# A change to a kernel

A Trainium2 kernel in raw Bass. Each change is traced through the code before it is run; then its result is given, and at the end why.

## The inputs

The reference program's inputs, by name, type and shape:

~~~text
x: float32 [6250, 64]
src: int32 [206250]
dst: int32 [206250]
edge_attr_64: float32 [206250, 64]
L0_gnn_u: float32 [16, 32]
L0_gnn_W1: float32 [128, 128]
L0_gnn_b1: float32 [128]
L0_gnn_W2: float32 [128, 128]
L0_gnn_b2: float32 [128]
L0_gnn_Wa: float32 [128, 224]
L0_gnn_ba: float32 [128]
L0_gnn_Wb: float32 [64, 128]
L0_gnn_bb: float32 [64]
~~~

## The kernel

This version passes the check below. Parts that the changes do not touch are left out, as marked.

~~~python
import concourse.bass as bass
from concourse import mybir
from contextlib import ExitStack
N, E, D, H, DU = 6250, 206250, 64, 128, 32
P = 128
TILE = 128
TPG = 4
GE = TILE * TPG
RING = 8
NG = -(-E // GE)
NT = NG * TPG
PAIRS = -(-NG // 2)
WIN = 64
GPP = 4
RB = -(-N // (P * 2)) * 2
NROWS = P * RB
RU = -(-N // P)
# ... lines 18 to 24 stand in the diff
NACC = 3
ZLEAD = 4
# ... lines 27 to 33 stand in the diff
def chunk_rows(c0, c1):
    return RCH * c0, min(RCH * c1, RB)
def kept_rows(c0, c1):
    return RCH * c0, min(RCH * c1, RU)
LAST_SORTED = 386
NBIN = RU
LO = P
BA = 7
CAP = 4
OVER = 60
PLACES = NBIN * CAP
HEAD = P - OVER
PW = 2 * P
# ... lines 47 to 57 stand in the diff
UNIT_RING, SPARE = 3, 3
TAIL_LAG, TAIL_LEAD = 5, 1
# ... lines 60 to 64 left out
BINNED = [g for g in range(NG) if is_sorted(g)]
PLAIN_NO = {g: n for n, g in enumerate(PLAIN)}
BINNED_NO = {g: n for n, g in enumerate(BINNED)}
NH = len(BINNED)
NV = NH // 2
BLOCKS = [BINNED[k:k + BLOCK] for k in range(0, NH, BLOCK)]
# ... lines 71 to 83 left out
    table, used, n = {}, [0] * NSETS, 0
# ... lines 85 to 96 left out
def unit_steps():
    at = {}
# ... lines 99 to 105 left out
    for q in range(UNITS):
        s = firsts[-1] + (q if q < alone else alone + (q - alone) // 2)
        at.setdefault(s, []).append((len(BLOCKS) - 1, q))
# ... lines 109 to 116 stand in the diff
LOADS_AT = {}
for at, units in sorted(UNITS_AT.items()):
    for k, q in units:
# ... lines 120 to 129 left out
    return sum(len(u) for at, u in UNITS_AT.items() if at <= s)
def arrived(m):
    parts = {n: unit_bins(q)[1] for (_, q), n in UNIT_NO.items()}
    return sum(parts[n] for n in users(m))
# ... lines 134 to 140 stand in the diff
    ACT = mybir.ActivationFunctionType
    AX = mybir.AxisListType
    ds = bass.ds
    table = nc.dram_tensor("p_table", (NROWS, H), f32, kind="Internal").ap()
    sums = [nc.dram_tensor(f"sums{k}", (NROWS, C), f32, kind="Internal").ap() for k in range(NSETS)]
    rows_src = nc.dram_tensor("rows_src", (P * GPP, GE), u16, kind="Internal").ap()
    rows_dst = nc.dram_tensor("rows_dst", (P, GPP * GE), u8, kind="Internal").ap()
    slots = nc.dram_tensor("slots", (NH, PLACES, TPG * W), f32, kind="Internal").ap()
    ctx = ExitStack()
    with ctx:
        def sb(name, shape, dt):
            return ctx.enter_context(nc.sbuf_tensor(name, shape, dt))
        def sem(name):
            return ctx.enter_context(nc.semaphore(name))
        x_sb = sb("x_sb", [P, RB, D], f32)
        h_sb = sb("h_sb", [P, RB, D], f32)
# ... lines 157 to 162 left out
        RW = GPP * GE
# ... lines 164 to 167 left out
        SQ = RB * D
        regA = sb("regA", [P, max(2 * RW + SQ, o3)], f32)
        src_ri = regA[:, 0:RW].bitcast(i32).rearrange("p (b e) -> p b e", e=GE)
        dst_ri = regA[:, RW:2 * RW].bitcast(i32).rearrange("p (b e) -> p b e", e=GE)
        sq = regA[:, 2 * RW:2 * RW + SQ].rearrange("p (r f) -> p r f", f=D)
# ... lines 173 to 175 left out
        X = regA[:, o2:o3].rearrange("p (s t f) -> p s t f", s=GRING, f=H)
        SA = regA[:, 0:NACC * NSETS * KC].rearrange("p (s k c) -> p s k c", s=NACC, k=NSETS)
        regB = sb("regB", [P, max(RB * H, NBIN * C)], f32)
        p_sb = regB[:, 0:RB * H].rearrange("p (r f) -> p r f", f=H)
# ... lines 180 to 182 left out
        def parts():
            at = [0]
            def take(width):
                at[0] += width
                assert at[0] <= WC
# ... lines 188 to 198 stand in the diff
        slot_sb = take(4 * TPG * W).rearrange("p (s h t c) -> p s h t c", s=2, h=2, t=TPG)
        BR = take(UNIT_RING * PAIR * TPG * W).rearrange("p (s b t c) -> p s b t c", s=UNIT_RING, b=PAIR, t=TPG)
        oh2 = take(2 * PAIR * TPG * LO).rearrange("p (s b t c) -> p s b t c", s=2, b=PAIR, t=TPG)
        take = parts()
# ... lines 203 to 208 left out
        take = parts()
# ... lines 210 to 213 left out
        zT = take(2 * GE).rearrange("p (s e) -> p s e", s=2)
        binF = sb("binF", [P, NS], f32)
# ... lines 216 to 222 stand in the diff
        toscrap = sb("toscrap", [P, NT], f32)
        base = sb("base", [1, P * GPP], i32)
        L = sb("L", [P, RING, H], f32)
        h1 = sb("h1", [P, 2, GE], f32)
# ... lines 227 to 234 left out
        over = sb("over", [P, 2, 2 * TPG - 1], bf16)
# ... lines 236 to 238 left out
        V = sb("V", [P, 2, W], f32)
# ... lines 240 to 246 left out
        prefix = sb("prefix", [P, P], bf16)
        bins = sb("bins", [P, NBIN], f32)
# ... lines 249 to 259 stand in the diff
        onesf = sb("onesf", [P, P], f32)
        onesb = sb("onesb", [P, P], bf16)
        winrow = sb("winrow", [P, 1], f32)
        oh_row = sb("oh_row", [P, 1], f32)
        scrapc = sb("scrapc", [P, 1], f32)
        epsc = sb("epsc", [P, 1], f32)
        midc = sb("midc", [P, 4], f32)
        w1x = sb("w1x", [P, 2, H], f32)
        w2 = sb("w2", [H, H], f32)
        wax = sb("wax", [P, 2, H], f32)
        waa = sb("waa", [H, H], f32)
# ... lines 271 to 277 stand in the diff
        bbb = sb("bbb", [P, D], f32)
        stat = sb("stat", [P, 5, RB], f32)
        viol = sb("viol", [P, 6], f32)
        mode = sb("mode", [1, 1], i32)
        rc = sb("rc", [P, 2, RCH], f32)
        bank = ctx.enter_context(nc.psum_tensor("bank", [P, 8, 512], f32))
# ... lines 284 to 289 left out
        def psL1(s):
            return bank[:, 2 + s, :]
        def psL2(s):
            return bank[:, 4 + s, :]
        psSum = bank[:, 6:8, 0:2 * W]
        def psSlot(t):
# ... lines 296 to 302 stand in the diff
        dst_cols_in = sem("dst_cols_in")
        base_in = sem("base_in")
        w1_in = sem("w1_in")
# ... lines 306 to 311 stand in the diff
        dve_step = sem("dve_step")
        act_step = sem("act_step")
        ln_centred = sem("ln_centred")
        ln_squared = sem("ln_squared")
        ln_var = sem("ln_var")
        ln_std = sem("ln_std")
        h_ready = sem("h_ready")
        hT_psum = sem("hT_psum")
        hT_ready = sem("hT_ready")
        p_psum = sem("p_psum")
        p_ready = sem("p_ready")
        table_stored = sem("table_stored")
        far_ready = sem("far_ready")
        viol_sum = sem("viol_sum")
        mode_ready = sem("mode_ready")
        src16_ready = sem("src16_ready")
        rows_stored = sem("rows_stored")
        dstR_ready = sem("dstR_ready")
        dst8_ready = sem("dst8_ready")
        srcF_ready = sem("srcF_ready")
        toscrap_ready = sem("toscrap_ready")
        seedable = sem("seedable")
        seeded = sem("seeded")
        xbb_ready = sem("xbb_ready")
        zb_psum = sem("zb_psum")
        biasz_ready = sem("biasz_ready")
        ea_in = [sem(f"ea_in{q}") for q in range(4)]
        win_in = [sem(f"win_in{q}") for q in range(RING)]
# ... lines 340 to 345 left out
        l1_done = sem("l1_done")
        h1_ready = sem("h1_ready")
# ... lines 348 to 377 left out
        unit_done = sem("unit_done")
# ... lines 379 to 391 stand in the diff
        gS_ready = sem("gS_ready")
# ... lines 393 to 403 left out
        def wait(eng, s, value):
            if value > 0:
                eng.wait_ge(s, value)
# ... lines 407 to 414 left out
                eng.wait_ge(slot_done, TPG * (BINNED_NO[g] + 1))
# ... lines 416 to 476 stand in the diff
                            sp.wait_ge(mask_ready, PLAIN_NO[ROW_PAIRS[m - 2][-1]] + 1)
                        r = src_row(s) // 2 * 2
                        sp.dma_start(sB[:, m % 2, :, :].rearrange("p i e -> p (i e)"), rows_src[r:r + 2, :].rearrange("(a i) e -> a (i e)", a=1).broadcast_to([P, 2 * GE])).then_inc(sB_in[m % 2], 16)
# ... lines 480 to 514 left out
            for c in range(NCH + OLAG):
# ... lines 516 to 520 left out
                if c >= OLAG:
                    n = c - OLAG
                    sp.wait_ge(o_ready, n + 1)
                    r0, r1 = kept_rows(n, n + 1)
                    sp.dma_start(out_v[:, r0:r1, :], o_sb[:, r0:r1, :]).then_inc(stored, 16)
# ... lines 526 to 543 stand in the diff
            nc.gpsimd.iota(lows[:, :, :], [[1, PAIR], [NBIN, LO]], base=0, channel_multiplier=0, allow_small_or_imprecise_dtypes=True).then_inc(consts, 1)
            nc.gpsimd.iota(weight[:, :].bitcast(i32), [[0, 1]], base=TOP, channel_multiplier=-(1 << 23)).then_inc(consts, 1)
            pool.wait_ge(consts, CONSTS)
            nc.gpsimd.tensor_scalar(weight25[:, :], weight[:, :], 2.5, None, ALU.mult).then_inc(consts, 1)
            nc.gpsimd.tensor_copy(h2[:, :, :, C], weight[:, :].unsqueeze(2).broadcast_to([P, 2, TPG])).then_inc(consts, 1)
            nc.gpsimd.affine_select(out=ident[:, :], in_=ident[:, :], compare_op=ALU.not_equal, fill=1.0, base=0,
                                    pattern=[[-1, P]], channel_multiplier=1).then_inc(consts, 1)
            nc.gpsimd.affine_select(out=tri[:, :], in_=tri[:, :], compare_op=ALU.is_ge, fill=0.0, base=0,
# ... lines 552 to 595 stand in the diff
            pool.reg_load(nought, zeros[0:1, 0:1].bitcast(i32))
            pool.reg_add(bound, nought, NROWS - 1)
            last_row = pool.alloc_register("last_row")
            pool.reg_add(last_row, nought, NROWS - 1)
            def gather(n):
                s = n % GRING
                wait(pool, gathered[s], 16 * TPG * (n // GRING))
# ... lines 603 to 682 left out
            with pool.If(general == 1):
                pool.wait_ge(rows_stored, 32)
                for s in range(-GLEAD, NG + VLAG):
# ... lines 686 to 733 stand in the diff
                if t == 0:
                    wait(act, slot_out[n % 2], 32 * (n // 2))
                    wait(act, vpre_ready, n - 1)
                nc.scalar.activation(slot_sb[:, n % 2, :, t, :], psSlot(t), ACT.Copy).then_inc(slot_ready, 1)
            def seed(g):
# ... lines 739 to 745 stand in the diff
            for s in range(STEPS):
# ... lines 747 to 753 stand in the diff
                    act.wait_ge(sum_done, n + 1)
# ... lines 755 to 757 left out
                    nc.scalar.activation(scat[:, n % 4, :, :].rearrange("p (a t) c -> p a (t c)", a=2), psSum, ACT.Copy).then_inc(scat_ready, 1)
# ... lines 759 to 797 left out
        def _(dve):
            VE = nc.vector
            count = [0]
            def link(ins):
                count[0] += 1
                ins.then_inc(dve_step, 1)
                dve.wait_ge(dve_step, count[0])
            half = (WIN - 1) / 2
            VE.memset(zeros[:, :], 0.0).then_inc(zeroed, 1)
# ... lines 807 to 867 stand in the diff
                row = over[:, k, 0:TPG].copy()
                return bass.AP(row.tensor, row.offset, [list(row.ap[0]), [1, TPG], [1, TPG - 1]])
# ... lines 870 to 879 left out
            for s in range(-3, STEPS + 1):
# ... lines 881 to 951 left out
                for k, q in UNITS_AT.get(s + 1, ()):
# ... lines 953 to 955 left out
                    wait(dve, unit_done, m - 1)
                    for i in range(nb):
                        made = VE.scalar_tensor_tensor(out=oh2[0:rows, m % 2, i, :, :], in0=loaded(m)[0:rows, i, :, C:W].broadcast_to([rows, TPG, LO]), scalar=-float(b),
# ... lines 959 to 965 stand in the diff
                if c < NCH:
# ... lines 967 to 980 left out
                if c >= 3:
# ... lines 982 to 984 left out
                    VE.tensor_tensor(o_sb[:, r0:r1, :], bank[:, 4 + n % 2, 0:(r1 - r0) * D].rearrange("p (r f) -> p r f", f=D),
                                    x_sb[:, r0:r1, :], ALU.add).then_inc(o_ready, 1)
        @block.tensor
# ... lines 988 to 997 stand in the diff
                        pe.wait_ge(hT_ready, c - 1)
                    r0, r1 = chunk_rows(c, c + 1)
                    for q in range((r1 - r0) // 2):
                        r = r0 + 2 * q
                        last = T.transpose(bank[:, c % 2, q * P:(q + 1) * P], h_sb[:, r:r + 2, :].rearrange("p r f -> p (r f)"), ident[:, :])
                    last.then_inc(hT_psum, 1)
                if c >= 1:
                    n = c - 1
                    pe.wait_ge(hT_ready, n + 1)
                    if n >= 2:
                        pe.wait_ge(p_ready, n - 1)
                    r0, r1 = chunk_rows(n, n + 1)
# ... lines 1010 to 1040 stand in the diff
                elif is_sorted(g):
                    pe.wait_ge(slot_ready, TPG * (BINNED_NO[g] + 1))
            def free_row(s):
                wait(pe, vmask_ready, sum(1 for g in BINNED if closes(g) and g <= s - VBC - 1))
# ... lines 1045 to 1224 left out
~~~

## The check

Each version is built for the chip and then run in the instruction-level simulator with its race detector on. The run must end, and the outputs must be finite and agree with the reference within bounds. A version can fail by a data race, a semaphore race, a deadlock, NaN or inf, wrong values, a read of memory that it has not written, or a refusal by the build. The simulator fills memory that was never written with NaN and refuses most reads of bytes that still belong to an earlier tile. The race detector takes semaphore waits and drains, with what follows from them, as order. Queue order serves between TensorE's matmuls and transposes, except in the row-tile case below; on another engine it does not order a compute instruction's write after an earlier compute instruction's read, whatever the distance. It also counts as data races, when nothing orders them, two engines on one PSUM bank and 32-partition quadrant, reads included; two matmuls from different row tiles of one tiling mode into one bank and quadrant; and two Pool instructions in which different Q7 cores both read or both write the same 16 partitions, the cores being counted from each operand's start partition. A wait on an engine's compute instruction covers its earlier compute instructions. Most reads of SBUF or PSUM bytes last written under another tensor's name are refused, padding included.

## Change 1, to the kernel above

~~~diff
--- before.py
+++ after.py
@@ -18,7 +18,7 @@
 NKEPT = P * RU
 RCH = 4
 NCH = -(-RB // RCH)
-HALVES = [(0, 7), (7, NCH)]
+PIECES = [(0, 4), (4, 8), (8, NCH)]
 C = H + 1
 SCRAP = N
 GRING, GLEAD = 4, 3
@@ -27,7 +27,7 @@
 OLAG = 8
 NSETS = 4
 ZQ = 5
-ZFIRST, ZMID = 9, 2
+ZEARLY, ZFIRST, ZMID = 4, 9, 2
 ZAFTER = (0, 1, 1, 1, 1, 1, 2, 2)
 EPS = 1e-5
 assert ZFIRST + ZMID + sum(ZAFTER) == ZQ * NSETS and NG <= P * GPP and N + P < NROWS and N + WIN <= NROWS
@@ -47,11 +47,17 @@
 W = C + 1
 BLOCK = 32
 QLAG, VPRE, VREAD, VBC, VMASK, VSUM, VLAG = 6, 3, 7, 6, 7, 8, 5
-ODD = 208
+ODD = 196
 NS = ODD * TPG
-NTP = 2 * NS
 PACK = 16
 NPACK = NS // PACK
+WIDE = PACK * BA
+ROUNDS = [[(0, 4), (4, 5)]] + [[(a, a + 4), (a + 4, a + 8)] for a in range(5, 45, 8)] + [[(45, 49)]]
+PARTS = [part for parts in ROUNDS for part in parts]
+EARLY = 3
+DIGITS_AT = (0, PACK * ROUNDS[EARLY][0][0], NS)
+OVER_ROWS = len(PARTS) * (PACK // TPG)
+HOT_DVE = 4
 MAGIC = 12582912.0
 PAIR = 2
 UNITS = -(-NBIN // PAIR)
@@ -109,8 +115,9 @@
     return at
 UNITS_AT = unit_steps()
 STEPS = max(max(UNITS_AT) + TAIL_LEAD + 1, NG + VSUM + 1)
-CONSTS = 17
-DERIVED = 10
+CONSTS = 16
+DERIVED = 6
+MASKED = 7
 TOP = 190 << 23
 XBB_STEP = 200
 UNIT_NO = {kq: n for n, kq in enumerate(kq for s in sorted(UNITS_AT) for kq in UNITS_AT[s])}
@@ -134,7 +141,7 @@
 def unit_bins(q):
     return PAIR * q, min(PAIR, NBIN - PAIR * q)
 assert LO * NBIN == NKEPT >= N and OVER + PLACES == PW and 2 * OVER <= P and NH == 2 * NV and NG + max(VSUM, VLAG) < STEPS and LAST_SORTED <= 2 * ODD
-assert NBIN == BA * BA and PACK * BA <= P and NS % (4 * PACK) == 0 and all(len(units) == 1 for units in UNITS_AT.values() if units[0][0] < len(BLOCKS) - 1)
+assert NBIN == BA * BA and PACK * BA <= P and NS == NPACK * PACK and PARTS[-1][1] == NPACK and 2 * NS <= NT and all(len(units) == 1 for units in UNITS_AT.values() if units[0][0] < len(BLOCKS) - 1)
 def build(nc, x, src_cols, dst_cols, src_rows, dst_rows, ea, u, w1t, b1, w2t, b2, wat, ba, wbt, bb, out):
     f32, bf16, i32, u16, u8 = mybir.dt.float32, mybir.dt.bfloat16, mybir.dt.int32, mybir.dt.uint16, mybir.dt.uint8
     ALU = mybir.AluOpType
@@ -188,11 +195,11 @@
                 return regC[:, at[0] - width:at[0]]
             return take
         take = parts()
-        srcI = take(NTP).bitcast(i32)
+        srcI = take(NT).bitcast(i32)
         quot = take(NS)
-        A1 = take(NS * BA // 2).bitcast(bf16).rearrange("p (a c) -> p a c", c=BA)
-        A2 = take(NS * BA // 2).bitcast(bf16).rearrange("p (a c) -> p a c", c=BA)
-        spill = take(4 * PACK * BA).bitcast(bf16).rearrange("p (s a c) -> p s a c", s=2, a=4)
+        A1 = take(NS * BA // 2).bitcast(bf16).rearrange("p (n c a) -> p n c a", c=BA, a=PACK)
+        A2 = take(NS * BA // 2).bitcast(bf16).rearrange("p (n c a) -> p n c a", c=BA, a=PACK)
+        spill = take(8 * WIDE).bitcast(bf16).rearrange("p (s j c) -> p s j c", s=2, j=2)
         take = parts()
         S = take(4 * GE).rearrange("p (s t e) -> p s t e", s=4, t=TPG)
         perm = take(2 * TPG * PW).rearrange("p (s t c) -> p s t c", s=2, t=TPG)
@@ -216,7 +223,7 @@
         unitF = sb("unitF", [P, NS], f32)
         src16 = sb("src16", [P, GPP, GE], u16)
         dstR = sb("dstR", [P, GPP, GE], bf16)
-        srcF = sb("srcF", [P, NTP], f32)
+        srcF = sb("srcF", [P, NT], f32)
         dst8 = sb("dst8", [P, GPP, GE], u8)
         dB = dstR[:, :, :].rearrange("p b e -> p (b e)").bitcast(u8).rearrange("p (s b e) -> p s b e", s=2, b=GPP)
         sB = src16[:, :, :].rearrange("p (s i) e -> p s i e", s=2)
@@ -249,11 +256,11 @@
         ranks = sb("ranks", [P, CAP], f32)
         overs = sb("overs", [P, OVER], f32)
         lows = sb("lows", [P, PAIR, LO], f32)
-        same = sb("same", [PACK * BA, PACK, BA], f32)
-        group4 = sb("group4", [PACK * BA, PACK // TPG], bf16)
-        full = sb("full", [PACK // TPG, 1], f32)
-        over4 = sb("over4", [PACK // TPG, NPACK], f32)
-        spilt = sb("spilt", [PACK * BA, NPACK], bf16)
+        same = sb("same", [WIDE, 4, BA, PACK], f32)
+        gpad = sb("gpad", [WIDE, 2 * OVER_ROWS - PACK // TPG], bf16)
+        group4 = gpad[:, OVER_ROWS - PACK // TPG:OVER_ROWS]
+        full = sb("full", [OVER_ROWS, 1], f32)
+        over4 = sb("over4", [OVER_ROWS, 2, 4], f32)
         zeros = sb("zeros", [P, NROWS // P // ZQ * C], f32)
         ident = sb("ident", [P, P], f32)
         tri = sb("tri", [P, P], f32)
@@ -271,7 +278,8 @@
         wau = sb("wau", [DU, H], f32)
         wb = sb("wb", [H, D], f32)
         u0 = sb("u0", [DU, 1], f32)
-        b1b = sb("b1b", [P, H], f32)
+        b1c = sb("b1c", [H, 1], f32)
+        warm = sb("warm", [P, 1], f32)
         b2b = sb("b2b", [P, H], f32)
         bac = sb("bac", [H, 1], f32)
         biasz = sb("biasz", [H, 1], f32)
@@ -296,7 +304,7 @@
             return bank[:, 6 + t % 2, 0:2 * W].rearrange("p (h c) -> p h c", h=2)
         def psZ(c):
             return bank[:, (2, 3, 6, 7)[c % 4], :]
-        x_in = [sem(f"x_in{n}") for n in range(2)]
+        x_in = [sem(f"x_in{n}") for n in range(len(PIECES))]
         src_rows_in = sem("src_rows_in")
         dst_rows_in = sem("dst_rows_in")
         src_cols_in = sem("src_cols_in")
@@ -306,6 +314,8 @@
         w2_in = sem("w2_in")
         b2_in = sem("b2_in")
         wz_in = sem("wz_in")
+        u_in = sem("u_in")
+        w_zeroed = sem("w_zeroed")
         consts = sem("consts")
         zeroed = sem("zeroed")
         set_zeroed = [sem(f"set_zeroed{k}") for k in range(NSETS)]
@@ -379,13 +389,14 @@
         acc_ready = sem("acc_ready")
         ends_zeroed = sem("ends_zeroed")
         digits_ready = sem("digits_ready")
-        A12_ready = sem("A12_ready")
+        hot_ready = [sem(f"hot_ready{n}") for n in range(2)]
+        unitF_ready = sem("unitF_ready")
+        group4_ready = sem("group4_ready")
         bin_step = sem("bin_step")
         binF_ready = sem("binF_ready")
         spill_psum = sem("spill_psum")
         spill_ready = sem("spill_ready")
-        spilt_ready = sem("spilt_ready")
-        tiles_psum = sem("tiles_psum")
+        spill_used = sem("spill_used")
         full_ready = sem("full_ready")
         gB_in = sem("gB_in")
         gstep = sem("gstep")
@@ -416,61 +427,65 @@
         @block.sync
         def _(sp):
             x_v = x[0:NKEPT, :].rearrange("(p r) f -> p r f", p=P)
-            for n, (c0, c1) in enumerate(HALVES):
+            table_v = table[0:NKEPT, :].rearrange("(p r) f -> p r f", p=P)
+            def zero(k):
+                q = k % ZQ
+                sp.dma_start(sums[k // ZQ][q * NROWS // ZQ:(q + 1) * NROWS // ZQ, :].rearrange("(p b) c -> p (b c)", p=P), zeros[:, :]).then_inc(set_zeroed[k // ZQ], 16)
+            def store_p(n):
+                c0, c1 = PIECES[n]
+                r0, r1 = kept_rows(c0, c1)
+                sp.wait_ge(p_ready, c1)
+                sp.dma_start(table_v[:, r0:r1, :], p_sb[:, r0:r1, :]).then_inc(table_stored, 16)
+            for n, (c0, c1) in enumerate(PIECES):
                 r0, r1 = kept_rows(c0, c1)
                 sp.dma_start(x_sb[:, r0:r1, :], x_v[:, r0:r1, :]).then_inc(x_in[n], 16)
             sp.dma_start(dst_ri, dst_rows).then_inc(dst_rows_in, 16)
             sp.dma_start(src_ri, src_rows).then_inc(src_rows_in, 16)
-            sp.wait_ge(consts, CONSTS + DERIVED)
-            for q in range(2):
-                sp.dma_start(w1x[q * D:(q + 1) * D, q, :], w1t[0:D, :]).then_inc(w1_in, 16)
-            sp.dma_start(b1b[:, :], b1.partition_broadcast(P)).then_inc(w1_in, 16)
+            sp.wait_ge(zeroed, 1)
+            sp.dma_start(table[NKEPT:NROWS, :], zeros[:, 0:H]).then_inc(ends_zeroed, 16)
+            sp.dma_start(out[NKEPT:NROWS, :], zeros[:, 0:D]).then_inc(ends_zeroed, 16)
+            for k in range(ZEARLY):
+                zero(k)
             sp.dma_start(L[0:D, :, :], w1t[D:2 * D, :].unsqueeze(1).broadcast_to([D, RING, H])).then_inc(w2_in, 16)
             sp.dma_start(w2[:, :], w2t).then_inc(w2_in, 16)
             with nc.allow_non_contiguous_dma("first dst of each group"):
                 sp.dma_start(base[0:1, :], dst_rows[:, :, 0:1].rearrange("(a s) b o -> a (s b o)", a=1)).then_inc(base_in, 16)
-            def zero(k):
-                q = k % ZQ
-                sp.dma_start(sums[k // ZQ][q * NROWS // ZQ:(q + 1) * NROWS // ZQ, :].rearrange("(p b) c -> p (b c)", p=P), zeros[:, :]).then_inc(set_zeroed[k // ZQ], 16)
-            def store_p(n):
-                c0, c1 = HALVES[n]
-                r0, r1 = kept_rows(c0, c1)
-                sp.wait_ge(p_ready, c1)
-                sp.dma_start(table_v[:, r0:r1, :], p_sb[:, r0:r1, :]).then_inc(table_stored, 16)
-            table_v = table[0:NKEPT, :].rearrange("(p r) f -> p r f", p=P)
-            sp.wait_ge(zeroed, 1)
-            sp.dma_start(table[NKEPT:NROWS, :], zeros[:, 0:H]).then_inc(ends_zeroed, 16)
-            sp.dma_start(out[NKEPT:NROWS, :], zeros[:, 0:D]).then_inc(ends_zeroed, 16)
-            for k in range(ZFIRST):
+            sp.wait_ge(w_zeroed, 2)
+            for q in range(2):
+                sp.dma_start(wax[q * D:(q + 1) * D, q, :], wat[0:D, :]).then_inc(wz_in, 16)
+            sp.dma_start(waa[:, :], wat[D:D + H, :]).then_inc(wz_in, 16)
+            sp.dma_start(wb[:, :], wbt).then_inc(wz_in, 16)
+            sp.dma_start(bbb[:, :], bb.partition_broadcast(P)).then_inc(wz_in, 16)
+            for k in range(ZEARLY, ZFIRST):
                 zero(k)
             store_p(0)
+            sp.wait_ge(dst8_ready, 1)
+            sp.dma_start(rows_dst, dst8[:, :, :].rearrange("p b e -> p (b e)")).then_inc(rows_stored, 16)
             store_p(1)
+            sp.wait_ge(src16_ready, 1)
+            sp.dma_start(rows_src.rearrange("(p b) e -> p b e", b=GPP), src16[:, :, :]).then_inc(rows_stored, 16)
             for k in range(ZMID):
                 zero(ZFIRST + k)
-            sp.wait_ge(src16_ready, 1)
-            sp.dma_start(rows_src.rearrange("(p b) e -> p b e", b=GPP), src16[:, :, :]).then_inc(rows_stored, 16)
-            sp.wait_ge(dst8_ready, 1)
-            sp.dma_start(rows_dst, dst8[:, :, :].rearrange("p b e -> p (b e)")).then_inc(rows_stored, 16)
+            store_p(2)
             sp.wait_ge(base_in, 16)
             sp.wait_ge(w2_in, 32)
-            sp.wait_ge(far_ready, 1)
             for s in range(STEPS):
                 if s < NG:
                     if s % 2 == 0:
                         wait(sp, l1_done, s - RING + 2)
                         sp.dma_start(R[0:D, s % RING:s % RING + 2, :], ea[s // 2].rearrange("f (q e) -> f q e", q=2)).then_inc(ea_in[(s // 2) % 4], 16)
-                    wait(sp, l1_done, s - RING + 1)
-                    if s == 0:
-                        sp.wait_ge(table_stored, 32)
-                        sp.wait_ge(ends_zeroed, 32)
-                    row = sp.value_load(base[0:1, s:s + 1], min_val=0, max_val=N - 1)
-                    sp.dma_start(L[D:P, s % RING, :], table[ds(row, WIN), :]).then_inc(win_in[s % RING], 16)
                     if s == 0:
                         sp.wait_ge(rows_stored, 32)
                     if s % GPP == 0:
                         i = s // GPP
                         wait(sp, oh_ready, GPP * (i - 1))
                         sp.dma_start(dB[D:P, i % 2, :, :].rearrange("p b e -> p (b e)"), rows_dst[i].partition_broadcast(P - D)).then_inc(dB_in[i % 2], 16)
+                    wait(sp, l1_done, s - RING + 1)
+                    if s == 0:
+                        sp.wait_ge(table_stored, 16 * len(PIECES))
+                        sp.wait_ge(ends_zeroed, 32)
+                    row = sp.value_load(base[0:1, s:s + 1], min_val=0, max_val=N - 1)
+                    sp.dma_start(L[D:P, s % RING, :], table[ds(row, WIN), :]).then_inc(win_in[s % RING], 16)
                     if s in ROW_PAIR_AT:
                         m = ROW_PAIR_AT[s]
                         if m >= 2:
@@ -526,18 +541,19 @@
             sp.wait_ge(stored, 16 * NCH)
         @block.gpsimd
         def _(pool):
+            nc.gpsimd.memset(w1x[:, :, :], 0.0).then_inc(w_zeroed, 1)
+            nc.gpsimd.memset(wax[:, :, :], 0.0).then_inc(w_zeroed, 1)
             nc.gpsimd.memset(ident[:, :], 0.0).then_inc(consts, 1)
             nc.gpsimd.memset(tri[:, :], 1.0).then_inc(consts, 1)
             nc.gpsimd.memset(onesf[:, :], 1.0).then_inc(consts, 1)
             nc.gpsimd.memset(onesb[:, :], 1.0).then_inc(consts, 1)
             nc.gpsimd.memset(h2[:, :, :, H:W], 1.0).then_inc(consts, 1)
-            nc.gpsimd.memset(w1x[:, :, :], 0.0).then_inc(consts, 1)
-            nc.gpsimd.memset(wax[:, :, :], 0.0).then_inc(consts, 1)
             nc.gpsimd.iota(winrow[:, :], [[0, 1]], base=-D, channel_multiplier=1, allow_small_or_imprecise_dtypes=True).then_inc(consts, 1)
             nc.gpsimd.iota(scrapc[:, :], [[0, 1]], base=SCRAP, channel_multiplier=1, allow_small_or_imprecise_dtypes=True).then_inc(consts, 1)
             nc.gpsimd.memset(prefix[:, :], 1.0).then_inc(consts, 1)
-            nc.gpsimd.memset(same[:, :, :], 1.0).then_inc(consts, 1)
-            nc.gpsimd.memset(group4[:, :], 1.0).then_inc(consts, 1)
+            nc.gpsimd.memset(same[:, :, :, :], 0.0).then_inc(consts, 1)
+            nc.gpsimd.memset(gpad[:, 0:OVER_ROWS - PACK // TPG], 0.0).then_inc(consts, 1)
+            nc.gpsimd.memset(gpad[:, OVER_ROWS:], 0.0).then_inc(consts, 1)
             nc.gpsimd.iota(bins[:, :], [[1, NBIN]], base=0, channel_multiplier=0, allow_small_or_imprecise_dtypes=True).then_inc(consts, 1)
             nc.gpsimd.iota(ranks[:, :], [[1, CAP]], base=64, channel_multiplier=0, allow_small_or_imprecise_dtypes=True).then_inc(consts, 1)
             nc.gpsimd.iota(overs[:, :], [[1, OVER]], base=64, channel_multiplier=0, allow_small_or_imprecise_dtypes=True).then_inc(consts, 1)
@@ -552,44 +568,44 @@
                                     pattern=[[-1, P]], channel_multiplier=1).then_inc(consts, 1)
             nc.gpsimd.affine_select(out=prefix[:, :], in_=prefix[:, :], compare_op=ALU.is_ge, fill=0.0, base=0,
                                     pattern=[[1, P]], channel_multiplier=-1).then_inc(consts, 1)
-            nc.gpsimd.affine_select(out=same[:, :, :], in_=same[:, :, :], compare_op=ALU.is_ge, fill=0.0, base=0,
-                                    pattern=[[-BA, PACK], [0, BA]], channel_multiplier=1).then_inc(consts, 1)
-            nc.gpsimd.affine_select(out=group4[:, :], in_=group4[:, :], compare_op=ALU.is_ge, fill=0.0, base=0,
-                                    pattern=[[-TPG * BA, PACK // TPG]], channel_multiplier=1).then_inc(consts, 1)
-            pool.wait_ge(consts, CONSTS + 7)
+            pool.wait_ge(consts, CONSTS + 5)
             nc.gpsimd.affine_select(out=prefix[:, :], in_=prefix[:, :], compare_op=ALU.not_equal, fill=64.0, base=0,
                                     pattern=[[1, P]], channel_multiplier=-1).then_inc(consts, 1)
-            nc.gpsimd.affine_select(out=same[:, :, :], in_=same[:, :, :], compare_op=ALU.is_ge, fill=0.0, base=BA - 1,
-                                    pattern=[[BA, PACK], [0, BA]], channel_multiplier=-1).then_inc(consts, 1)
-            nc.gpsimd.affine_select(out=group4[:, :], in_=group4[:, :], compare_op=ALU.is_ge, fill=0.0, base=TPG * BA - 1,
-                                    pattern=[[TPG * BA, PACK // TPG]], channel_multiplier=-1).then_inc(consts, 1)
-            pool.wait_ge(consts, CONSTS + DERIVED)
+            for c in range(BA):
+                if c:
+                    pool.wait_ge(consts, CONSTS + 6 + c)
+                nc.gpsimd.affine_select(out=same[:, :, :, :], in_=same[:, :, :, :], compare_op=ALU.not_equal, fill=1.0, base=-PACK * c,
+                                        pattern=[[0, 4], [0, BA], [-1, PACK]], channel_multiplier=1).then_inc(consts, 1)
+            pool.wait_ge(consts, CONSTS + DERIVED + MASKED)
             G = nc.gpsimd
             bstep = [0]
             def whole(ins):
                 bstep[0] += 1
                 ins.then_inc(bin_step, 1)
                 pool.wait_ge(bin_step, bstep[0])
-            def floored(to, of, by):
-                whole(G.tensor_scalar(to, of, 1.0 / by, -(by - 1) / (2.0 * by), ALU.mult, ALU.add))
-                whole(G.tensor_scalar(to, to, MAGIC, None, ALU.add))
-                whole(G.tensor_scalar(to, to, MAGIC, None, ALU.subtract))
             pool.wait_ge(src_cols_in, 16)
-            G.iota(srcF[:, NT:NTP], [[0, NTP - NT]], base=0, channel_multiplier=1, allow_small_or_imprecise_dtypes=True).then_inc(srcF_ready, 1)
-            G.tensor_copy(srcF[:, 0:NT], srcI[:, 0:NT]).then_inc(srcF_ready, 1)
-            pool.wait_ge(srcF_ready, 2)
+            G.tensor_copy(srcF[:, :], srcI).then_inc(srcF_ready, 1)
+            pool.wait_ge(srcF_ready, 1)
             odd = srcF[:, 0:2 * NS].rearrange("p (i h t) -> p i h t", h=2, t=TPG)[:, :, 1, :]
             quots = quot.rearrange("p (i t) -> p i t", t=TPG)
-            floored(quots, odd, NBIN)
-            whole(G.tensor_scalar(quots, quots, -float(NBIN), None, ALU.mult))
+            whole(G.tensor_scalar(quots, odd, 1.0 / NBIN, -(NBIN - 1) / (2.0 * NBIN), ALU.mult, ALU.add))
+            whole(G.tensor_scalar(quot, quot, MAGIC, 1.0, ALU.add, ALU.mult))
+            whole(G.tensor_scalar(quot, quot, MAGIC, -float(NBIN), ALU.subtract, ALU.mult))
             G.tensor_tensor(binF[:, :].rearrange("p (i t) -> p i t", t=TPG), quots, odd, ALU.add).then_inc(binF_ready, 1)
             pool.wait_ge(binF_ready, 1)
-            floored(quot, binF[:, :], BA)
-            G.tensor_scalar(unitF[:, :], quot, -float(BA), None, ALU.mult).then_inc(digits_ready, 1)
-            pool.wait_ge(digits_ready, 1)
-            G.tensor_tensor(unitF[:, :], unitF[:, :], binF[:, :], ALU.add).then_inc(digits_ready, 1)
+            whole(G.tensor_scalar(quot, binF[:, :], 1.0 / BA, -(BA - 1) / (2.0 * BA), ALU.mult, ALU.add))
+            whole(G.tensor_scalar(quot, quot, MAGIC, 1.0, ALU.add, ALU.mult))
+            G.tensor_scalar(quot, quot, MAGIC, 1.0, ALU.subtract, ALU.mult).then_inc(digits_ready, 1)
+            pool.wait_ge(src_rows_in, 16)
+            G.tensor_copy(src16[:, :, :].rearrange("p (q i) e -> p i q e", q=2), src_ri.rearrange("p (i q) e -> p i q e", q=2)).then_inc(src16_ready, 1)
+            pool.wait_ge(unitF_ready, 1)
+            for n in range(2):
+                a0, a1 = DIGITS_AT[n], DIGITS_AT[n + 1]
+                for c in range(HOT_DVE, BA):
+                    G.tensor_scalar(A1[:, a0 // PACK:a1 // PACK, c, :], unitF[:, a0:a1].rearrange("p (n a) -> p n a", a=PACK), float(c), 1.0, ALU.is_equal, ALU.mult).then_inc(hot_ready[n], 1)
+            G.tensor_scalar(toscrap[:, :], srcF[:, :], -1.0, scrapc[:, :], ALU.mult, ALU.add).then_inc(toscrap_ready, 1)
             pool.wait_ge(mode_ready, 1)
-            pool.wait_ge(table_stored, 32)
+            pool.wait_ge(table_stored, 16 * len(PIECES))
             nought = pool.alloc_register("nought")
             bound = pool.alloc_register("bound")
             pool.wait_ge(zeroed, 1)
@@ -686,48 +702,59 @@
                     step(s, True)
         @block.scalar
         def _(act):
+            act.dma_start(srcI, src_cols).then_inc(src_cols_in, 16)
+            act.wait_ge(w_zeroed, 1)
+            for q in range(2):
+                act.dma_start(w1x[q * D:(q + 1) * D, q, :], w1t[0:D, :]).then_inc(w1_in, 16)
+            act.wait_ge(zeroed, 2)
+            nc.scalar.activation(warm[:, :], epsc[:, :], ACT.Sqrt)
             act.dma_start(b2b[:, :], b2.partition_broadcast(P)).then_inc(b2_in, 16)
-            act.dma_start(srcI[:, 0:NT], src_cols).then_inc(src_cols_in, 16)
-            act.wait_ge(consts, CONSTS + DERIVED)
-            for q in range(2):
-                act.dma_start(wax[q * D:(q + 1) * D, q, :], wat[0:D, :]).then_inc(wz_in, 16)
-            act.dma_start(waa[:, :], wat[D:D + H, :]).then_inc(wz_in, 16)
-            act.dma_start(wau[:, :], wat[D + H:D + H + DU, :]).then_inc(wz_in, 16)
-            act.dma_start(wb[:, :], wbt).then_inc(wz_in, 16)
-            with nc.allow_non_contiguous_dma("two columns of a float per partition"):
-                act.dma_start(u0[:, :], u[0:1, :].rearrange("a k -> k a")).then_inc(wz_in, 16)
-                act.dma_start(bac[:, :], ba.rearrange("(k a) -> k a", a=1)).then_inc(wz_in, 16)
-            act.dma_start(bbb[:, :], bb.partition_broadcast(P)).then_inc(wz_in, 16)
-            act.wait_ge(ln_centred, 1)
-            (a0, a1), (a2, a3) = [chunk_rows(c0, c1) for c0, c1 in HALVES]
-            nc.scalar.activation(sq[:, a0:a1, :], h_sb[:, a0:a1, :], ACT.Square).then_inc(ln_squared, 1)
-            act.wait_ge(ln_centred, 2)
-            nc.scalar.activation(sq[:, a2:a3, :], h_sb[:, a2:a3, :], ACT.Square).then_inc(ln_squared, 1)
-            act.wait_ge(ln_var, 1)
-            nc.scalar.activation(stat[:, 2, a0:a1], stat[:, 1, a0:a1], ACT.Sqrt, bias=epsc[:, :], scale=1.0 / D).then_inc(ln_std, 1)
-            act.wait_ge(ln_var, 2)
-            nc.scalar.activation(stat[:, 2, a2:a3], stat[:, 1, a2:a3], ACT.Sqrt, bias=epsc[:, :], scale=1.0 / D).then_inc(ln_std, 1)
-            act.wait_ge(src_rows_in, 16)
-            nc.scalar.activation(src16[:, :, :].rearrange("p (q i) e -> p i q e", q=2), src_ri.rearrange("p (i q) e -> p i q e", q=2), ACT.Copy).then_inc(src16_ready, 1)
-            for c in range(NCH):
-                act.wait_ge(hT_psum, c + 1)
+            with nc.allow_non_contiguous_dma("columns of a float per partition"):
+                act.dma_start(b1c[:, :], b1.rearrange("(k a) -> k a", a=1)).then_inc(b2_in, 16)
+                act.dma_start(u0[:, :], u[0:1, :].rearrange("a k -> k a")).then_inc(u_in, 16)
+                act.dma_start(bac[:, :], ba.rearrange("(k a) -> k a", a=1)).then_inc(u_in, 16)
+            act.dma_start(wau[:, :], wat[D + H:D + H + DU, :]).then_inc(u_in, 16)
+            def square(n):
+                r0, r1 = chunk_rows(*PIECES[n])
+                act.wait_ge(ln_centred, n + 1)
+                nc.scalar.activation(sq[:, r0:r1, :], h_sb[:, r0:r1, :], ACT.Square).then_inc(ln_squared, 1)
+            def root(n):
+                r0, r1 = chunk_rows(*PIECES[n])
+                act.wait_ge(ln_var, n + 1)
+                nc.scalar.activation(stat[:, 2, r0:r1], stat[:, 1, r0:r1], ACT.Sqrt, bias=epsc[:, :], scale=1.0 / D).then_inc(ln_std, 1)
+            def evac_hT(c):
                 r0, r1 = chunk_rows(c, c + 1)
                 q = (r1 - r0) // 2
+                act.wait_ge(hT_psum, c + 1)
                 nc.scalar.activation(hT[:, c, 0:q, :], bank[:, c % 2, 0:q * P].rearrange("p (q e) -> p q e", e=P), ACT.Copy).then_inc(hT_ready, 1)
-            act.wait_ge(dstR_ready, 1)
+            def evac_p(c):
+                r0, r1 = chunk_rows(c, c + 1)
+                act.wait_ge(p_psum, c + 1)
+                nc.scalar.activation(p_sb[:, r0:r1, :], bank[:, 2 + c % 2, 0:(r1 - r0) * H].rearrange("p (r f) -> p r f", f=H), ACT.Copy).then_inc(p_ready, 1)
+            square(0)
+            root(0)
+            square(1)
+            evac_hT(0)
+            for c in range(1, NCH + 1):
+                if c < NCH:
+                    evac_hT(c)
+                evac_p(c - 1)
+                if c == 1:
+                    root(1)
+                if c == 2:
+                    square(2)
+                if c == 3:
+                    root(2)
+                if c == 5:
+                    act.wait_ge(dstR_ready, 1)
+                    nc.scalar.activation(dst8[:, :, :], dstR[:, :, :], ACT.Copy).then_inc(dst8_ready, 1)
             act.wait_ge(zeroed, 4)
             nc.scalar.activation(far, dstR[:, :, :].rearrange("p b e -> p (b e)"), ACT.Abs, bias=midc[:, 0:1]).then_inc(act_step, 1)
             act.wait_ge(act_step, 1)
             nc.scalar.activation(far, far, ACT.Relu, bias=midc[:, 1:2], accum_out=viol[:, 1:2]).then_inc(far_ready, 1)
-            nc.scalar.activation(dst8[:, :, :], dstR[:, :, :], ACT.Copy).then_inc(dst8_ready, 1)
-            act.wait_ge(tiles_psum, 1)
-            nc.scalar.activation(over4[:, :], bank[0:PACK // TPG, 2, 0:NPACK], ACT.Relu, bias=midc[0:PACK // TPG, 2:3], accum_out=full[:, 0:1]).then_inc(full_ready, 1)
             act.wait_ge(far_ready, 1)
-            act.wait_ge(srcF_ready, 2)
-            act.wait_ge(consts, CONSTS + DERIVED)
-            nc.scalar.activation(toscrap[:, :], srcF[:, 0:NT], ACT.Identity, bias=scrapc[:, :], scale=-1.0).then_inc(toscrap_ready, 1)
             act.wait_ge(zb_psum, 1)
-            nc.scalar.activation(biasz[:, :], bank[:, 6, 0:1], ACT.Identity, bias=bac[:, :]).then_inc(biasz_ready, 1)
+            nc.scalar.activation(biasz[:, :], bank[:, 3, 0:1], ACT.Identity, bias=bac[:, :]).then_inc(biasz_ready, 1)
             def evac_slots(g, t):
                 n = BINNED_NO[g]
                 act.wait_ge(slot_done, TPG * n + t + 1)
@@ -739,7 +766,7 @@
                 if g >= 2:
                     act.wait_ge(h2_ready, g - 1)
                 nc.scalar.activation(psL2(g % 2).rearrange("p (t f) -> p t f", t=TPG), b2b[:, :].unsqueeze(1).broadcast_to([P, TPG, H]), ACT.Copy).then_inc(seeded, 1)
-            act.wait_ge(b2_in, 16)
+            act.wait_ge(b2_in, 32)
             act.wait_ge(seedable, 1)
             for g in range(2):
                 seed(g)
@@ -747,7 +774,7 @@
                 if s < NG:
                     act.wait_ge(l1_done, s + 1)
                     wait(act, l2_done, s - 1)
-                    nc.scalar.activation(h1[:, s % 2, :], psL1(s % 2), ACT.Relu).then_inc(h1_ready, 1)
+                    nc.scalar.activation(h1[:, s % 2, :], psL1(s % 2), ACT.Relu, bias=b1c[:, :]).then_inc(h1_ready, 1)
                 g = s - 2
                 if is_plain(g):
                     n = PLAIN_NO[g]
@@ -807,61 +834,94 @@
             VE.memset(epsc[:, :], EPS).then_inc(zeroed, 1)
             VE.memset(midc[:, 0:1], -half)
             VE.memset(midc[:, 1:2], -half - 0.5).then_inc(zeroed, 1)
-            VE.memset(midc[:, 2:3], -float(TPG * PLACES + OVER))
             VE.memset(x_sb[:, RU:RB, :], 0.0)
             VE.memset(viol[:, :], 0.0).then_inc(zeroed, 1)
-            for n, (c0, c1) in enumerate(HALVES):
-                r0, r1 = chunk_rows(c0, c1)
+            VE.memset(over[:, :, :], 0.0)
+            link(VE.memset(V[:, :, :], 0.0))
+            def marked(ins):
+                count[0] += 1
+                ins.then_inc(dve_step, 1)
+                return count[0]
+            def mean(n):
+                r0, r1 = chunk_rows(*PIECES[n])
                 dve.wait_ge(x_in[n], 16)
                 dve.wait_ge(zeroed, 4)
                 link(VE.tensor_reduce(stat[:, 0, r0:r1], x_sb[:, r0:r1, :], axis=AX.X, op=ALU.add))
-                link(VE.tensor_scalar(stat[:, 3, r0:r1], stat[:, 0, r0:r1], 1.0 / D, None, ALU.mult))
+                return marked(VE.tensor_scalar(stat[:, 3, r0:r1], stat[:, 0, r0:r1], 1.0 / D, None, ALU.mult))
+            def centre(n, mean_at):
+                r0, r1 = chunk_rows(*PIECES[n])
+                dve.wait_ge(dve_step, mean_at)
                 VE.tensor_tensor(h_sb[:, r0:r1, :], x_sb[:, r0:r1, :], stat[:, 3, r0:r1].unsqueeze(2).broadcast_to([P, r1 - r0, D]), ALU.subtract).then_inc(ln_centred, 1)
-            for n, (c0, c1) in enumerate(HALVES):
-                r0, r1 = chunk_rows(c0, c1)
+            def spread(n):
+                r0, r1 = chunk_rows(*PIECES[n])
                 dve.wait_ge(ln_squared, n + 1)
                 VE.tensor_reduce(stat[:, 1, r0:r1], sq[:, r0:r1, :], axis=AX.X, op=ALU.add).then_inc(ln_var, 1)
-            for n, (c0, c1) in enumerate(HALVES):
-                r0, r1 = chunk_rows(c0, c1)
+            def scale(n):
+                r0, r1 = chunk_rows(*PIECES[n])
                 dve.wait_ge(ln_std, n + 1)
                 link(VE.reciprocal(stat[:, 4, r0:r1], stat[:, 2, r0:r1]))
                 VE.scalar_tensor_tensor(out=h_sb[:, r0:r1, :], in0=h_sb[:, r0:r1, :], scalar=0.0, in1=stat[:, 4, r0:r1].unsqueeze(2).broadcast_to([P, r1 - r0, D]),
                                        op0=ALU.max, op1=ALU.mult).then_inc(h_ready, 1)
+            centre(0, mean(0))
+            mean1 = mean(1)
+            spread(0)
+            centre(1, mean1)
+            scale(0)
+            mean2 = mean(2)
+            spread(1)
+            centre(2, mean2)
+            scale(1)
+            spread(2)
             dve.wait_ge(dst_rows_in, 16)
             VE.tensor_tensor(dstR[:, :, :], dst_ri, dst_ri[:, :, 0:1].broadcast_to([P, GPP, GE]), ALU.subtract).then_inc(dstR_ready, 1)
-            dve.wait_ge(w1_in, 48)
-            for c in range(NCH):
-                dve.wait_ge(p_psum, c + 1)
-                r0, r1 = chunk_rows(c, c + 1)
-                VE.tensor_tensor(p_sb[:, r0:r1, :], bank[:, 2 + c % 2, 0:(r1 - r0) * H].rearrange("p (r f) -> p r f", f=H),
-                                b1b[:, :].unsqueeze(1).broadcast_to([P, r1 - r0, H]), ALU.add).then_inc(p_ready, 1)
-                if c >= NCH - BA:
-                    dve.wait_ge(digits_ready, 1)
-                    VE.tensor_scalar(A2[:, :, c - NCH + BA], quot, float(c - NCH + BA), None, ALU.is_equal).then_inc(A12_ready, 1)
+            scale(2)
+            def one_hot(digit, of, c, n):
+                a0, a1 = DIGITS_AT[n], DIGITS_AT[n + 1]
+                VE.tensor_scalar(digit[:, a0 // PACK:a1 // PACK, c, :], of[:, a0:a1].rearrange("p (n a) -> p n a", a=PACK), float(c), None, ALU.is_equal).then_inc(hot_ready[n], 1)
+            def spill_over(k):
+                dve.wait_ge(spill_psum, k + 1)
+                wait(dve, spill_used, k - 1)
+                b = (0, 6)[k % 2]
+                own = same[:, :, :, :].rearrange("p q c a -> p (q c a)")
+                if all(a1 - a0 == 4 for a0, a1 in ROUNDS[k]):
+                    w = len(ROUNDS[k])
+                    made = VE.scalar_tensor_tensor(out=spill[0:WIDE, k % 2, 0:w, :], in0=bank[0:WIDE, b:b + w, 0:4 * WIDE], scalar=float(CAP),
+                                                   in1=own.unsqueeze(1).broadcast_to([WIDE, w, 4 * WIDE]), op0=ALU.max, op1=ALU.mult)
+                else:
+                    for j, (a0, a1) in enumerate(ROUNDS[k]):
+                        w = (a1 - a0) * WIDE
+                        made = VE.scalar_tensor_tensor(out=spill[0:WIDE, k % 2, j, 0:w], in0=bank[0:WIDE, b + j, 0:w], scalar=float(CAP),
+                                                       in1=own[:, 0:w], op0=ALU.max, op1=ALU.mult)
+                made.then_inc(spill_ready, 1)
             dve.wait_ge(consts, CONSTS + DERIVED)
-            dve.wait_ge(digits_ready, 2)
+            dve.wait_ge(digits_ready, 1)
+            dve.wait_ge(binF_ready, 1)
+            VE.scalar_tensor_tensor(out=unitF[:, :], in0=quot, scalar=-float(BA), in1=binF[:, :], op0=ALU.mult, op1=ALU.add).then_inc(unitF_ready, 1)
             for c in range(BA):
-                VE.tensor_scalar(A1[:, :, c], unitF[:, :], float(c), None, ALU.is_equal).then_inc(A12_ready, 1)
-            wide = PACK * BA
-            for k in range(NPACK // 4):
-                dve.wait_ge(spill_psum, k + 1)
-                wait(dve, spilt_ready, k - 1)
-                VE.scalar_tensor_tensor(out=spill[0:wide, k % 2, :, :], in0=bank[0:wide, 4 + k % 2, 0:4 * wide].rearrange("p (a c) -> p a c", c=wide), scalar=float(CAP),
-                                       in1=same[:, :, :].rearrange("p a c -> p (a c)").unsqueeze(1).broadcast_to([wide, 4, wide]), op0=ALU.max, op1=ALU.mult).then_inc(spill_ready, 1)
-                dve.wait_ge(spill_ready, k + 1)
-                with nc.allow_low_precision("whole numbers up to 156"):
-                    VE.tensor_reduce(spilt[:, 4 * k:4 * k + 4], spill[0:wide, k % 2, :, :], axis=AX.X, op=ALU.add).then_inc(spilt_ready, 1)
+                one_hot(A2, quot, c, 0)
+            dve.wait_ge(unitF_ready, 1)
+            for c in range(HOT_DVE):
+                one_hot(A1, unitF, c, 0)
+            dve.wait_ge(consts, CONSTS + DERIVED + MASKED)
+            with nc.allow_low_precision("zeros and ones"):
+                VE.tensor_reduce(group4, same[:, 0, 0, :].rearrange("p (g t) -> p g t", t=TPG), axis=AX.X, op=ALU.add).then_inc(group4_ready, 1)
+            for c in range(BA):
+                one_hot(A2, quot, c, 1)
+            spill_over(0)
+            for c in range(HOT_DVE):
+                one_hot(A1, unitF, c, 1)
+            for k in range(1, len(ROUNDS)):
+                spill_over(k)
+            dve.wait_ge(spill_used, len(ROUNDS))
+            link(VE.tensor_reduce(over4[:, 0, :], bank[0:OVER_ROWS, 2, 0:4 * WIDE].rearrange("p (a c) -> p a c", c=WIDE), axis=AX.X, op=ALU.add))
+            VE.scalar_tensor_tensor(out=over4[:, 1, :], in0=over4[:, 0, :], scalar=TPG * PLACES + OVER + 0.5, in1=over4[:, 0, :],
+                                    op0=ALU.is_gt, op1=ALU.mult, accum_out=full[:, 0:1]).then_inc(full_ready, 1)
             dve.wait_ge(viol_sum, 1)
-            link(VE.tensor_scalar(viol[:, 2:3], bank[:, 7, 0:1], 0.0, None, ALU.is_gt))
+            link(VE.tensor_scalar(viol[:, 2:3], bank[:, 2, 0:1], 0.0, None, ALU.is_gt))
             VE.tensor_copy(mode[0:1, 0:1], viol[0:1, 2:3]).then_inc(mode_ready, 1)
             link(VE.scalar_tensor_tensor(out=oh_row[:, :], in0=viol[:, 2:3], scalar=-1e6, in1=winrow[:, :], op0=ALU.mult, op1=ALU.add))
-            dve.wait_ge(srcF_ready, 2)
+            dve.wait_ge(srcF_ready, 1)
             dve.wait_ge(toscrap_ready, 1)
-            dve.wait_ge(binF_ready, 1)
-            dve.wait_ge(spilt_ready, NPACK // 4)
-            dve.wait_ge(tiles_psum, 1)
-            link(VE.memset(over[:, :, :], 0.0))
-            link(VE.memset(V[:, :, :], 0.0))
             def sB_of(g):
                 return sB[:, ROW_PAIR_OF[g] % 2, src_row(g) % 2, :]
             def flags_before(k):
@@ -959,7 +1019,7 @@
                                                        in1=lows[0:rows, i, :].unsqueeze(1).broadcast_to([rows, TPG, LO]), op0=ALU.add, op1=ALU.is_equal)
                     made.then_inc(oh2_ready, 1)
                 if s == XBB_STEP:
-                    dve.wait_ge(wz_in, 16 * 8)
+                    dve.wait_ge(wz_in, 16 * 5)
                     VE.tensor_tensor(x_sb[:, :, :], x_sb[:, :, :], bbb[:, :].unsqueeze(1).broadcast_to([P, RB, D]), ALU.add).then_inc(xbb_ready, 1)
             dve.wait_ge(xbb_ready, 1)
             for c in range(NCH + 3):
@@ -988,10 +1048,14 @@
         def _(pe):
             T = nc.tensor
             pe.wait_ge(consts, CONSTS + DERIVED)
-            pe.wait_ge(w1_in, 48)
+            pe.wait_ge(zeroed, 4)
+            for k in range(2):
+                last = T.matmul(psL2(k), ident[:, :], zeros[:, 0:GE], start=True, stop=True)
+            last.then_inc(seedable, 1)
+            pe.wait_ge(w1_in, 32)
             for c in range(NCH + 1):
                 if c < NCH:
-                    for n, (c0, _) in enumerate(HALVES):
+                    for n, (c0, _) in enumerate(PIECES):
                         if c == c0:
                             pe.wait_ge(h_ready, n + 1)
                     if c >= 2:
@@ -1010,31 +1074,43 @@
                     for q in range((r1 - r0) // 2):
                         last = T.matmul(bank[:, 2 + n % 2, 2 * q * H:2 * (q + 1) * H], hT[:, n, q, :], w1x[:, :, :].rearrange("p s f -> p (s f)"), start=True, stop=True)
                     last.then_inc(p_psum, 1)
-            pe.wait_ge(A12_ready, 2 * BA)
-            wide = PACK * BA
-            for k in range(NPACK // 4):
+            pe.wait_ge(p_ready, NCH)
+            pe.wait_ge(u_in, 48)
+            T.matmul(bank[:, 3, 0:1], wau[:, :], u0[:, :], start=True, stop=True).then_inc(zb_psum, 1)
+            def count_tiles(k):
+                if k == 0:
+                    pe.wait_ge(hot_ready[0], 2 * BA)
+                if k == EARLY:
+                    pe.wait_ge(hot_ready[1], 2 * BA)
                 wait(pe, spill_ready, k - 1)
-                for q in range(4):
-                    a = PACK * (4 * k + q)
-                    last = T.matmul(bank[0:wide, 4 + k % 2, q * wide:(q + 1) * wide], A2[:, a:a + PACK, :].rearrange("p a c -> p (a c)"),
-                                    A1[:, a:a + PACK, :].rearrange("p a c -> p (a c)"), start=True, stop=True)
+                for j, (a0, a1) in enumerate(ROUNDS[k]):
+                    for a in range(a0, a1):
+                        last = T.matmul(bank[0:WIDE, (0, 6)[k % 2] + j, (a - a0) * WIDE:(a - a0 + 1) * WIDE], A2[:, a, :, :].rearrange("p c a -> p (c a)"),
+                                        A1[:, a, :, :].rearrange("p c a -> p (c a)"), start=True, stop=True)
                 last.then_inc(spill_psum, 1)
-            pe.wait_ge(spilt_ready, NPACK // 4)
-            pe.wait_ge(zeroed, 4)
-            for k in range(2):
-                last = T.matmul(psL2(k), ident[:, :], zeros[:, 0:GE], start=True, stop=True)
-            last.then_inc(seedable, 1)
-            T.matmul(bank[0:PACK // TPG, 2, 0:NPACK], group4[:, :], spilt[:, :], start=True, stop=True).then_inc(tiles_psum, 1)
+            def add_totals(k):
+                if k == 0:
+                    pe.wait_ge(group4_ready, 1)
+                pe.wait_ge(spill_ready, k + 1)
+                for j, (a0, a1) in enumerate(ROUNDS[k]):
+                    at = PARTS.index((a0, a1))
+                    first = OVER_ROWS - (at + 1) * (PACK // TPG)
+                    last = T.matmul(bank[0:OVER_ROWS, 2, 0:(a1 - a0) * WIDE], gpad[:, first:first + OVER_ROWS], spill[0:WIDE, k % 2, j, 0:(a1 - a0) * WIDE],
+                                    start=at == 0, stop=at == len(PARTS) - 1)
+                last.then_inc(spill_used, 1)
+            for k in range(len(ROUNDS)):
+                count_tiles(k)
+                if k >= 1:
+                    add_totals(k - 1)
+            add_totals(len(ROUNDS) - 1)
+            pe.wait_ge(full_ready, 1)
             pe.wait_ge(far_ready, 1)
-            T.matmul(bank[:, 7, 0:1], onesf[:, :], viol[:, 1:2], start=True, stop=False)
-            pe.wait_ge(full_ready, 1)
-            T.matmul(bank[:, 7, 0:1], onesf[0:PACK // TPG, :], full[:, :], start=False, stop=True).then_inc(viol_sum, 1)
-            pe.wait_ge(wz_in, 16 * 8)
-            T.matmul(bank[:, 6, 0:1], wau[:, :], u0[:, :], start=True, stop=True).then_inc(zb_psum, 1)
+            T.matmul(bank[:, 2, 0:1], onesf[:, :], viol[:, 1:2], start=True, stop=False)
+            T.matmul(bank[:, 2, 0:1], onesf[0:OVER_ROWS, :], full[:, :], start=False, stop=True).then_inc(viol_sum, 1)
+            pe.wait_ge(wz_in, 16 * 5)
             pe.wait_ge(w2_in, 32)
             pe.wait_ge(mode_ready, 1)
             pe.wait_ge(biasz_ready, 1)
-            pe.wait_ge(p_ready, NCH)
             def free_sums(g):
                 if is_plain(g):
                     pe.wait_ge(scat_ready, PLAIN_NO[g] + 1)
~~~

### Trace

1. Hunks in order.
- Constants: PIECES (0,4),(4,8),(8,13); ZEARLY=4; ODD 196, ROUNDS, PARTS, EARLY, CONSTS 16, DERIVED 6, MASKED 7.
- regC: srcI, A1, A2, spill resized. srcF, same, gpad, full, over4, b1c and warm reshaped or added.
- Semaphores: three x_in, u_in, w_zeroed, hot_ready, unitF_ready, group4_ready, spill_used.
- SP: loads, zeroing and stores reordered; `far_ready` wait deleted; the dB load moved before the window load.
- Pool: constants, digits, src16, part of A1, toscrap.
- ACT: loads, LayerNorm pieces, hT and p evacuation; dst8 now ahead of far; h1 gets a bias.
- DVE: LayerNorm by pieces, one-hots, spill, over4.
- PE: seeding first, zb in bank 3, counting in banks 0, 1, 6, 7, totals in bank 2.

2. Sizes. N=6250, RU=49, RB=50, NCH=13, NG=403, NT=1612. NS=784 and NPACK=49. ROUNDS has 7 entries: widths 4+1, five of 4+4, then 4. PARTS is 13, ending at 49, and OVER_ROWS is 52. 2*NS=1568 is at most NT, and 386 is at most 392. The assert holds. EARLY=3 gives ROUNDS[3][0][0]=21, so DIGITS_AT is (0, 336, 784); rounds 0 to 2 read packs below 21.

3. regC. srcI 1612 + quot 784 + A1 and A2 5488 + spill 896 = 8780 words. The next view already takes S 2048, perm 2048, slot_sb 2080, BR 3120, oh2 2048 = 11344, so WC is larger. Spill holds 1792 bf16 = 2*2*448. It fits.

4. consts. First batch: five (ident, tri, onesf, onesb, h2), winrow, scrapc, prefix, same, two gpad, bins, ranks, overs, lows, weight = 16. Then weight25, the h2 copy and three selects make 21, and the second prefix select makes 22 = CONSTS+DERIVED. The c loop waits 23 at c=1 and 28 at c=6, ending at 29 = CONSTS+DERIVED+MASKED. Each trip waits for the previous one. Closed.

5. Mask and totals. same is 1 where p = 16c+a, thus p mod 16 = a. group4 sums four a's into gpad columns 48:52. For part `at`, `first` is 48-4*at: 48 at the first, 24 at part 6, 0 at part 12, so its four rows land at 4*at. Part 0 has start=True over 448 columns of bank 2, and later parts add onto them. Part 1 is 112 wide and touches a subset. The threshold 4*196+60+0.5 matches the old bias. Values are right.

6. hot_ready. Each half gets 7 for A2, 4 DVE columns and 3 Pool columns of A1: 14 = 2*BA. Pool waits `unitF_ready`, and DVE writes other columns. Closed.

7. PSUM. Could count_tiles meet an evacuation? PE waits hT_ready 13 before the last p chunk, then `p_ready, NCH`, so banks 0 to 3 are free. Round 2 returns to bank 0 after spill_ready 1. Bank 3 is read by ACT for biasz and PE waits `biasz_ready`. Bank 2 is reused for viol only after `full_ready`, which follows the linked DVE reduce. Clean.

8. Deadlock in LayerNorm. ACT runs square(0), root(0), square(1), evac_hT(0), then root(1) at c=1, square(2) at c=2, root(2) at c=3 and dst8 at c=5. DVE runs scale(0), spread(1), scale(1) (needs root(1)), spread(2), dstR, scale(2). evac_hT(4) needs scale(1), and evac_hT(8) needs scale(2). Neither loops back. Weight counts: wz_in has 5 DMAs, u_in 3, b2_in 2, w1_in 2; waits are 80, 48, 32, 32. They agree.

9. The deleted SP wait. dB is a view of dstR: `dB = dstR[:, :, :]...bitcast(u8)`. At s=0, i=0, SP issues `sp.dma_start(dB[D:P, i % 2, :, :]..., rows_dst[i]...)`, which writes partitions 64 to 127 in the first 2048 bytes of dstR's rows. Who still reads dstR then? ACT has two reads: dst8 at c==5, and after the chunk loop `nc.scalar.activation(far, dstR[:, :, :]..., ACT.Abs, ...)`, covering all 128 partitions.

10. Does anything order the far read before that DMA? SP's waits ahead of it are zeroed, w_zeroed, p_ready 4, 8 and 13, dst8_ready 1, src16_ready 1, base_in, w2_in and rows_stored 32; `wait(sp, oh_ready, GPP * (i - 1))` has value -4 and vanishes, and l1_done at s=0 is likewise non-positive.
- dst8_ready comes from the ACT instruction at c=5, ahead of far. A wait on it covers earlier ACT work only.
- p_ready 13 comes from evac_p(12), the last trip; far is issued after it.
- src16_ready is now a Pool copy that waits for src_rows_in and digit steps, none tied to far.
- rows_stored follows from dst8_ready and src16_ready.
Before the change, far preceded dst8 on ACT and SP also held `sp.wait_ge(far_ready, 1)`; both orders are gone. far_ready is now awaited by ACT itself and by PE before viol_sum, neither on SP's path to this DMA.

11. Could the later waits help? `table_stored, 48` and `ends_zeroed` now stand after the dB DMA and do not derive from far anyway. The second dB slot, i=1 at s=4, also waits for nothing downstream before its issue except oh_ready 0 and the s=4 window load's table reads. So the pair is an ACT read against a DMA write of the same bytes, unordered. The Trainium skill says that engines run independently and synchronise only through semaphores. In time far may well finish first, but the detector goes by order. The definition of `far` is left out, so a further overlap with R cannot be judged.

12. Forecast. Counts, masks, banks and the LayerNorm chain close. The unordered pair of step 10, ACT's read of dstR for far against SP's first dB load, exists on every schedule and comes before any output is compared. A data race is expected first.

Verdict before the run: it fails with a data race (chance of passing: 5 in 100).

### Result

The version failed with a data race.

~~~text
RaceCondition: Single-core race (core 0)
WRITE(dstR) without proper synchronization with prior op READ(dstR) which is Activation instruction #43, but this WRITE is only synchronized with Activation instructions through #42. The current op is SDMA packets on HWDGE queue of SP (qSPDynamicHW) engines 0,1,2,3,4,5,6,7,8,9,10,11,12,13,14,15 (#32 on engine 0).
Prior Instruction I-27991 : ACT Activation wait:S[zeroed]>=4 out=[dt.bfloat16@regA_set+8192:[[16448, 128], [1, 2048]]] in=[dt.bfloat16@dstR_set:[[2048, 128], [1, 2048]], dt.float32@midc_set:[[4, 128], [1, 1]], 1, 0] func=ActivationFunctionType.Abs  update:S[act_step]++1
Current Instruction I-94 :  SP DMACopy wait:S[rows_stored]>=32 out=[dt.uint8@dstR_set+262144:[[4096, 64], [1, 2048]]] in=[dt.uint8@rows_dst_set:[[0, 64], [1, 2048]]] queue=qSPDynamicHW mode=Copy oob_is_err=True cce_op=AluOpType.bypass single_packet=False ant_dge_precooked=False  update:S[dB_in0]+=16
~~~

## Trying a fix

Steps 9 and 10 found it: Activation #43, I-27991, is the far read of dstR; I-94 is the first dB load, ordered only through #42, the dst8 copy. SP must await far_ready. Waiting before the loop also covers both dB slots and the R load.

~~~diff
--- before.py
+++ after.py
@@ -470,4 +470,5 @@
             sp.wait_ge(base_in, 16)
             sp.wait_ge(w2_in, 32)
+            sp.wait_ge(far_ready, 1)
             for s in range(STEPS):
                 if s < NG:
~~~

The Relu that raises far_ready follows the Abs read through act_step, so the wait orders both before every load in SP's loop. It adds no increment or storage. It cannot close a cycle: far needs only dstR, zeroed and the ACT chunk loop, none of which needs the SP loop. The moved dst8 copy and split LayerNorm stay. A second fault in the large change, perhaps through left-out lines, is the remaining risk. Chance of passing: 85 in 100.

The patched version passed the check.

The run confirms that the added wait closes the reported pair; the patched version was not run on a chip. The cause errs in "through #42, the dst8 copy": fifteen chunk evacuations separate `dst8` from the Abs, and #42 fits `evac_p(12)`. "SP must await far_ready" is too strong, since `act_step` 1 would do. This cure also orders the first R load after `far`, which the reported pair does not need.

## Why change 1 failed

The rule that decides: an engine read before a DMA write of the same bytes needs a path of semaphore waits or drains. It comes from the check, and the Trainium skill's architecture overview agrees that engines synchronise only through semaphores. Before the change, SP's `far_ready` wait and the place of `far` ahead of `dst8` on ACT each gave that path. Bytes landing under the Abs on a chip could corrupt the range test that sets `mode` (not run).

The trace in hindsight. Steps 9 and 10 decided it, and they hold.

One statement is false. Step 11 says the s=4 `dB` load waits for nothing "except oh_ready 0 and the s=4 window load's table reads". That window load is issued after the `dB` load of the same trip and is no wait; `GPP * (i - 1)` is 0 there, so no `oh_ready` wait is emitted either. In the patched version the `far_ready` wait before the loop orders that load too.

The other recounted numbers hold. Whether `far` overlaps R stays open, because the lines are left out: no message named R, and the patched version's wait would hide such a conflict.

To carry over. When a change deletes a wait or reorders one engine's reads of a buffer that a DMA later overwrites through another view, list every reader and check that the waits ahead of the DMA cover the last reader on each engine, directly or through something ordered after it.
